# A change to a kernel

A Trainium2 kernel in Tile. Each change is traced through the code before it is run; then its result is given, and at the end why.

## The inputs

From the reference program:

~~~python
kernel_name = 'mk_cond_resid_d4_seqx_r4_21c2b9'
~~~

The reference program's inputs, by name, type and shape:

~~~text
x: float32 [8, 256, 512]
cond_2048: float32 [8, 512]
L0_cond_Wq: float32 [256, 256]
L0_cond_Wo: float32 [256, 256]
L1_cond_W_emb: float32 [512, 1024]
L1_cond_b_emb: float32 [1024]
L1_cond_g_norm: float32 [512]
L1_cond_W_qkv: float32 [512, 1536]
L1_cond_g_q: float32 [32]
L1_cond_g_k: float32 [32]
L1_cond_W_out: float32 [512, 512]
L2_cond_coupling: float32 [512, 512]
L2_cond_bias: float32 [512]
L3_cond_W_ih: float32 [512, 1536]
L3_cond_W_hh: float32 [512, 1536]
L3_cond_b_ih: float32 [1536]
L3_cond_b_hh: float32 [1536]
~~~

## The kernel

This version passes the check below.

~~~python
import math
from contextlib import ExitStack
import concourse.bass as bass
from concourse import mybir
from concourse.masks import make_identity
from concourse._compat import with_exitstack
F32 = mybir.dt.float32
AF = mybir.ActivationFunctionType
ALU = mybir.AluOpType
AX = mybir.AxisListType
PSUM = bass.MemoryType.PSUM
P = 128
B, T, D = 8, 256, 512
NJ = D // P
def attention(ctx, tc, cst, x, cond, wqT, woT, w_emb, b_emb, g_norm, w_qkv, g_q, g_k, w_out, follow):
    nc = tc.nc
    ident = cst["ident"]
    condT = cst["condT"]
    NEG = 1e30
    EPS = 1e-6
    DH = 32
    SC = 1.0 / math.sqrt(DH)
    U = 8
    wp = ctx.enter_context(tc.tile_pool(name="a_w", bufs=1))
    big = ctx.enter_context(tc.tile_pool(name="a_big", bufs=1))
    two = ctx.enter_context(tc.tile_pool(name="a_two", bufs=2))
    sm = ctx.enter_context(tc.tile_pool(name="a_sm", bufs=6))
    first = ExitStack()
    fone = first.enter_context(tc.tile_pool(name="a_fone", bufs=1, side="right"))
    ftwo = first.enter_context(tc.tile_pool(name="a_ftwo", bufs=2, side="right"))
    ps_s = ctx.enter_context(tc.tile_pool(name="a_ps_s", bufs=6, space=PSUM))
    ps_c = ctx.enter_context(tc.tile_pool(name="a_ps_c", bufs=1, space=PSUM))
    def bank(shape, name):
        return ps_s.tile(shape, F32, tag="s", name=name)
    def line(name):
        return sm.tile([P, D], F32, tag="line", name=name, bufs=6)
    dram = ctx.enter_context(tc.tile_pool(name="a_dram", bufs=1, space=bass.MemoryType.DRAM))
    x2d = {}
    xs, mks = {}, {}
    def load(b):
        xs[b] = two.tile([P, 2, D], F32, tag="x", name=f"x_{b}", bufs=4)
        nc.sync.dma_start(xs[b], x[b].rearrange("(k p) t -> p k t", p=P))
        mks[b] = fone.tile([P, D], F32, tag="mk", name=f"mk_{b}", bufs=2)
        nc.sync.dma_start(mks[b], cond[b].partition_broadcast(P))
    wq_sb = fone.tile([P, 2, 256], F32, name="wq_sb")
    with tc.manual_schedule():
        nc.sync.dma_start(wq_sb, wqT.rearrange("(k p) e -> p k e", p=P))
        load(0)
        cst["rest"]()
        vec = wp.tile([12, P], F32, name="vec")
        nc.sync.dma_start(vec[0:8, :], b_emb.rearrange("(f p) -> f p", p=P))
        nc.sync.dma_start(vec[8:12, :], g_norm.rearrange("(f p) -> f p", p=P))
        gq_sb = wp.tile([P, 1], F32, name="gq_sb")
        gk_sb = wp.tile([P, 1], F32, name="gk_sb")
        for i in range(4):
            nc.sync.dma_start(gq_sb[32 * i : 32 * i + 32, :], g_q.unsqueeze(1))
            nc.sync.dma_start(gk_sb[32 * i : 32 * i + 32, :], g_k.unsqueeze(1))
        wemb = [
            two.tile([P, 2 * D], F32, tag=tag, name=f"wemb_{k}", bufs=bufs)
            for k, (tag, bufs) in enumerate((("qT", 1), ("kT", 1), ("vt", 2), ("vt", 2)))
        ]
        for k in range(NJ):
            nc.sync.dma_start(wemb[k], w_emb[k * P : (k + 1) * P, :])
        load(1)
        wo_sb = fone.tile([P, 2, 256], F32, name="wo_sb")
        nc.sync.dma_start(wo_sb, woT.rearrange("(k p) e -> p k e", p=P))
        wqkv_sb = wp.tile([P, NJ, 3 * D], F32, name="wqkv_sb")
        nc.sync.dma_start(wqkv_sb, w_qkv.rearrange("(k p) f -> p k f", p=P))
        wout_sb = wp.tile([P, NJ, D], F32, name="wout_sb")
        nc.sync.dma_start(wout_sb, w_out.rearrange("(k p) f -> p k f", p=P))
    gqs = wp.tile([P, 1], F32, name="gqs")
    mhalf = wp.tile([P, 16], F32, name="mhalf")
    nc.vector.memset(mhalf, -0.5)
    ones = wp.tile([P, P], F32, name="ones")
    nc.vector.memset(ones, 1.0)
    negT = wp.tile([P, NJ, B], F32, name="negT")
    nc.vector.tensor_scalar(negT, condT, NEG, -NEG, ALU.mult, ALU.add)
    mxp0 = [fone.tile([P, NJ, P], F32, name=f"mxp0_{i}") for i in range(2)]
    mxp1 = wp.tile([P, 2, P], F32, name="mxp1")
    for t in (*mxp0, mxp1):
        nc.vector.memset(t, 0.0)
    G = wp.tile([P, NJ, B], F32, name="G")
    shift = wp.tile([P, NJ, B], F32, name="shift")
    vecT = wp.tile([P, 12], F32, name="vecT")
    ssT = wp.tile([P, 8, B], F32, name="ssT")
    def modulation():
        nc.vector.tensor_scalar_mul(gqs, gq_sb, SC)
        pv = bank([P, 28], "pvs")
        nc.tensor.transpose(pv, cst["vecs"], ident[0:28, 0:28])
        nc.vector.tensor_copy(cst["vecS"], pv)
        pv = bank([P, 12], "pv")
        nc.tensor.transpose(pv, vec, ident[0:12, 0:12])
        nc.vector.tensor_copy(vecT, pv)
        pe = bank([P, 8, B], "pe")
        for f in range(8):
            for k in range(NJ):
                nc.tensor.matmul(
                    pe[:, f, :],
                    lhsT=wemb[k][:, f * P : (f + 1) * P],
                    rhs=condT[:, k, :],
                    start=(k == 0),
                    stop=(k == NJ - 1),
                )
        nc.vector.tensor_tensor(ssT, pe, vecT[:, 0:8].unsqueeze(2).to_broadcast([P, 8, B]), ALU.add)
        nc.vector.tensor_scalar_add(G, ssT[:, 0:NJ, :], 1.0)
        nc.vector.tensor_tensor(G, G, vecT[:, 8:12].unsqueeze(2).to_broadcast([P, NJ, B]), ALU.mult)
        nc.vector.tensor_copy(shift, ssT[:, NJ:8, :])
        for c in range(NJ):
            nc.vector.tensor_add(wout_sb[:, c, c * P : (c + 1) * P], wout_sb[:, c, c * P : (c + 1) * P], ident)
    def values(pc, half, v, exs):
        for k in range(2 * len(exs)):
            for h in range(4):
                nc.tensor.matmul(
                    pc[32 * h : 32 * h + 32, half, :],
                    lhsT=v(k, h) if half == 0 else ones[:, 0:DH],
                    rhs=exs[k // 2][h][:, k % 2, :],
                    start=(k == 0),
                    stop=(k == 2 * len(exs) - 1),
                )
    def weigh(pc, out, n):
        r = sm.tile([P, 256], F32, tag="r", name=f"r_{n}", bufs=2)
        nc.vector.reciprocal(r, pc[:, 1, :])
        nc.vector.tensor_mul(out, pc[:, 0, :], r)
    qms, qtoks, means, scs, bcs, pc0s, ctxTs = {}, {}, {}, {}, {}, {}, {}
    def project(b, e):
        if e == 0:
            qms[b] = ftwo.tile([P, 2, D], F32, tag="qm", name=f"qm_{b}")
            qtoks[b] = ftwo.tile([P, NJ, 256], F32, tag="qtok", name=f"qtok_{b}")
        ps = bank([P, D], f"psq_{b}_{e}")
        for k in range(2):
            nc.tensor.matmul(
                ps, lhsT=wq_sb[:, k, e * P : (e + 1) * P], rhs=xs[b][:, k, :], start=(k == 0), stop=(k == 1)
            )
        nc.vector.tensor_mul(qms[b][:, e, :], ps, mks[b])
        qt = line(f"qt_{b}_{e}")
        means[b, e] = sm.tile([P, 1], F32, tag="mean", name=f"mean_{b}_{e}")
        nc.scalar.activation(qt, ps, AF.Identity, accum_out=means[b, e])
        nc.gpsimd.tensor_scalar_mul(means[b, e], means[b, e], -1.0 / D)
        return qt
    def project_out(b, e, qt):
        pt = bank([P, NJ, P], f"ptq_{b}_{e}")
        for c in range(NJ):
            nc.tensor.transpose(pt[:, c, :], qt[:, c * P : (c + 1) * P], ident)
        nc.scalar.copy(qtoks[b][:, :, e * P : (e + 1) * P], pt)
    def scores0(b, e, kc):
        qm = qms[b]
        ss = [bank([P, D], f"s0_{b}_{e}_{kc}_{h}") for h in range(4)]
        for h in range(4):
            r = 32 * h
            nc.tensor.matmul(
                ss[h], lhsT=qm[r : r + 32, e, kc * P : (kc + 1) * P], rhs=qm[r : r + 32, e, :], start=True, stop=True
            )
        sc = ftwo.tile([P, 4, D], F32, tag="sc", name=f"sc_{b}_{e}_{kc}", bufs=6)
        for h in range(4):
            nc.scalar.copy(sc[:, h, :], ss[h])
        scs[b, e, kc] = sc
    def maxima0(b, e, qc):
        nc.vector.tensor_reduce(
            mxp0[e].rearrange("p q (h i) -> p q h i", i=32)[:, qc, :, 0], scs[b, e, qc], AX.X, ALU.max
        )
    def rows0(b, e):
        pt = bank([P, NJ, P], f"pm0_{b}_{e}")
        for qc in range(NJ):
            nc.tensor.transpose(pt[:, qc, :], mxp0[e][:, qc, :], ident)
        mrow = ftwo.tile([P, D], F32, tag="mrow", name=f"mrow0_{b}_{e}", bufs=1)
        nc.scalar.copy(mrow, pt.rearrange("p q n -> p (q n)"))
        bc = bcs[b, e] = ftwo.tile([P, 4, D], F32, tag="bc", name=f"bc_{b}_{e}")
        row = dram.tile([4, D], F32, tag="row", name=f"row_{b}_{e}", bufs=2)
        nc.sync.dma_start(row, mrow.rearrange("(h i) n -> h i n", i=32)[:, 0, :])
        nc.sync.dma_start(bc, row.rearrange("h n -> (h n)").partition_broadcast(P).rearrange("p (h n) -> p h n", h=4))
    def weights0(b, e, kc):
        sc = scs[b, e, kc]
        nc.vector.tensor_sub(sc, sc, bcs[b, e])
        nc.scalar.activation(sc, sc, AF.Exp, bias=negT[:, kc, b : b + 1], scale=SC)
    def values0(b, e, kc):
        if kc == 0:
            if e == 0:
                ctxTs[b] = fone.tile([P, 2, D], F32, tag="ctxT", name=f"ctxT_{b}")
            pc0s[b, e] = [ps_c.tile([P, D], F32, tag=f"c{i}", name=f"pc0_{b}_{e}_{i}") for i in range(2)]
        sc = scs.pop((b, e, kc))
        for half in range(2):
            for h in range(4):
                o = e * P + h * DH
                nc.tensor.matmul(
                    pc0s[b, e][half][32 * h : 32 * h + 32, :],
                    lhsT=qtoks[b][:, kc, o : o + DH] if half == 0 else ones[:, 0:DH],
                    rhs=sc[:, h, :],
                    start=(kc == 0),
                    stop=(kc == NJ - 1),
                )
    def weigh0(b, e):
        fill = ftwo.tile([P, D], F32, tag="fill", name=f"fill_{b}_{e}", bufs=1)
        nc.gpsimd.tensor_scalar(fill, mks[b], -1.0, means[b, e], ALU.add, ALU.mult)
        cx = ctxTs[b][:, e, :]
        pv, pn = pc0s[b, e]
        for i in range(2):
            t = slice(256 * i, 256 * i + 256)
            r = sm.tile([P, 256], F32, tag="r", name=f"r_0_{b}_{e}_{i}", bufs=2)
            nc.vector.reciprocal(r, pn[:, t])
            nc.vector.scalar_tensor_tensor(cx[:, t], r, 1e30, pv[:, t], ALU.min, ALU.mult)
        nc.gpsimd.tensor_tensor(cx, cx, mks[b], ALU.mult)
        nc.gpsimd.tensor_tensor(cx, cx, fill, ALU.add)
    def masked_out(b):
        for m in range(2):
            ps = bank([P, D], f"pso_{b}_{m}")
            for k in range(2):
                nc.tensor.matmul(
                    ps, lhsT=wo_sb[:, k, m * P : (m + 1) * P], rhs=ctxTs[b][:, k, :], start=(k == 0), stop=(k == 1)
                )
            nc.vector.tensor_add(xs[b][:, m, :], ps, xs[b][:, m, :])
    xhs, xnTs, qTs, kTs, vts, mrows1, exs1, oTs = {}, {}, {}, {}, {}, {}, {}, {}
    def normalize(b):
        ss = sm.tile([P, 2], F32, tag="ss", name=f"ss_{b}")
        xh = [line(f"xh_{b}_{m}") for m in range(2)]
        for m in range(2):
            nc.scalar.activation(xh[m], xs[b][:, m, :], AF.Square, accum_out=ss[:, m : m + 1])
        rr = sm.tile([P, 2], F32, tag="rr", name=f"rr_{b}")
        nc.gpsimd.tensor_scalar(rr, ss, 1.0 / D, EPS, ALU.mult, ALU.add)
        nc.gpsimd.tensor_tensor(rr, rr, mhalf[:, 0:2], ALU.pow)
        for m in range(2):
            nc.scalar.activation(xh[m], xs[b][:, m, :], AF.Copy, scale=rr[:, m : m + 1])
        xhs[b] = xh
    def modulate(b):
        xnT = xnTs[b] = big.tile([P, NJ, 256], F32, tag="xnT", name=f"xnT_{b}")
        xh = xhs[b]
        for c2 in range(2):
            pt = bank([P, 2, 256], f"ptx_{b}_{c2}")
            for i in range(2):
                c = 2 * c2 + i
                for m in range(2):
                    nc.tensor.transpose(pt[:, i, m * P : (m + 1) * P], xh[m][:, c * P : (c + 1) * P], ident)
            for i in range(2):
                c = 2 * c2 + i
                nc.scalar.activation(
                    xnT[:, c, :], pt[:, i, :], AF.Identity, bias=shift[:, c, b : b + 1], scale=G[:, c, b : b + 1]
                )
    def qkv(b, part, m):
        n = f"{b}_{m}_{part}"
        ps = bank([P, D], f"psqkv_{n}")
        for c in range(NJ):
            nc.tensor.matmul(
                ps,
                lhsT=xnTs[b][:, c, m * P : (m + 1) * P],
                rhs=wqkv_sb[:, c, part * D : (part + 1) * D],
                start=(c == 0),
                stop=(c == NJ - 1),
            )
        if part == 2:
            if m == 0:
                vts[b] = two.tile([P, 2, D], F32, tag="vt", name=f"vt_{b}", bufs=2)
            nc.scalar.copy(vts[b][:, m, :], ps)
            return None
        sq = line(f"sq_{n}")
        nc.scalar.activation(sq, ps, AF.Square)
        qr = line(f"qr_{n}")
        nc.scalar.copy(qr, ps)
        return sq, qr
    def qkv_norm(b, part, m, sq, qr):
        n = f"{b}_{m}_{part}"
        s16 = sm.tile([P, 16], F32, tag="s16", name=f"s16_{n}")
        nc.vector.tensor_reduce(s16, sq.rearrange("p (h d) -> p h d", d=DH), AX.X, ALU.add)
        r16 = sm.tile([P, 16], F32, tag="r16", name=f"r16_{n}")
        nc.gpsimd.tensor_scalar(r16, s16, 1.0 / DH, EPS, ALU.mult, ALU.add)
        nc.gpsimd.tensor_tensor(r16, r16, mhalf[:, 0:16], ALU.pow)
        nc.gpsimd.tensor_tensor(
            qr.rearrange("p (h d) -> p h d", d=DH),
            qr.rearrange("p (h d) -> p h d", d=DH),
            r16.unsqueeze(2).to_broadcast([P, 16, DH]),
            ALU.mult,
        )
    def qkv_out(b, part, m, qr):
        pt = bank([P, NJ, P], f"ptqk_{b}_{m}_{part}")
        for c in range(NJ):
            nc.tensor.transpose(pt[:, c, :], qr[:, c * P : (c + 1) * P], ident)
        ts, tag, g = ((qTs, "qT", gqs), (kTs, "kT", gk_sb))[part]
        if m == 0:
            ts[b] = two.tile([P, NJ, 256], F32, tag=tag, name=f"{tag}_{b}", bufs=1)
        nc.scalar.activation(ts[b][:, :, m * P : (m + 1) * P], pt, AF.Copy, scale=g)
    def maxima1(b, c):
        qT, kT = qTs[b], kTs[b]
        ss = [bank([P, 2, 256], f"n1_{b}_{c}_{h}") for h in range(4)]
        for qc in range(2):
            for h in range(4):
                r = 32 * h
                nc.tensor.matmul(
                    ss[h][:, qc, :],
                    lhsT=qT[r : r + 32, c, qc * P : (qc + 1) * P],
                    rhs=kT[r : r + 32, c, :],
                    start=True,
                    stop=True,
                )
        for h in range(4):
            nc.vector.tensor_reduce(mxp1[:, :, 32 * h], ss[h], AX.X, ALU.max)
    def rows1(b, c):
        pt = bank([P, 2, P], f"pm1_{b}_{c}")
        for qc in range(2):
            nc.tensor.transpose(pt[:, qc, :], mxp1[:, qc, :], ident)
        mrows1[b, c] = two.tile([P, 256], F32, tag="mrow1", name=f"mrow1_{b}_{c}")
        nc.scalar.activation(mrows1[b, c], pt.rearrange("p q n -> p (q n)"), AF.Copy, scale=-1.0)
    def weights1(b, c):
        qT, kT, mrow = qTs[b], kTs[b], mrows1[b, c]
        ss = [bank([P, 2, 256], f"s1_{b}_{c}_{h}") for h in range(4)]
        for i in range(2):
            for h in range(4):
                r = 32 * h
                nc.tensor.matmul(
                    ss[h][:, i, :],
                    lhsT=kT[r : r + 32, c, i * P : (i + 1) * P],
                    rhs=qT[r : r + 32, c, :],
                    start=True,
                    stop=False,
                )
            for h in range(4):
                r = 32 * h
                nc.tensor.matmul(
                    ss[h][:, i, :], lhsT=ones[r : r + 1, :], rhs=mrow[r : r + 1, :], start=False, stop=True
                )
        exs1[b, c] = []
        for h in range(4):
            ex = sm.tile([P, 2, 256], F32, tag="ex1", name=f"ex1_{b}_{c}_{h}", bufs=4)
            nc.scalar.activation(ex, ss[h], AF.Exp)
            exs1[b, c].append(ex)
    def values1(b, c):
        if c == 0:
            oTs[b] = big.tile([P, NJ, 256], F32, tag="oT", name=f"oT_{b}")
        pc = bank([P, 2, 256], f"pc1_{b}_{c}")
        for half in range(2):
            values(pc, half, lambda k, h: vts[b][:, k, c * P + h * DH : c * P + (h + 1) * DH], [exs1[b, c]])
        weigh(pc, oTs[b][:, c, :], f"1_{b}_{c}")
    def modulated_out(b, m):
        n = f"{b}_{m}"
        ps = bank([P, D], f"psx2_{n}")
        for c in range(NJ):
            nc.tensor.matmul(
                ps, lhsT=oTs[b][:, c, m * P : (m + 1) * P], rhs=wout_sb[:, c, :], start=(c == 0), stop=(c == NJ - 1)
            )
        x2 = line(f"x2_{n}")
        nc.vector.tensor_tensor(
            x2.rearrange("p (m j i) -> p j m i", j=NJ, m=NJ),
            ps.rearrange("p (j m i) -> p j m i", j=NJ, m=NJ),
            xs[b][:, m, :].rearrange("p (j m i) -> p j m i", j=NJ, m=NJ),
            ALU.add,
        )
        return x2
    def modulated_turn(b, m, x2):
        pt = bank([P, NJ, P], f"ptx2_{b}_{m}")
        for j in range(NJ):
            nc.tensor.transpose(pt[:, j, :], x2[:, j * P : (j + 1) * P], ident)
        if "x2T" in cst:
            nc.scalar.copy(cst["x2T"][:, :, b, m * P : (m + 1) * P], pt)
            return
        o = line(f"x2o_{b}_{m}")
        nc.scalar.copy(o, pt.rearrange("p j n -> p (j n)"))
        x2d[b, m] = dram.tile([P, D], F32, name=f"x2d_{b}_{m}")
        nc.sync.dma_start(x2d[b, m], o)
    PARTS = ((2, 0), (2, 1), (1, 0), (1, 1), (0, 0), (0, 1))
    norms, parts, HEADS, OUT = [], {}, [], []
    for b in range(B):
        per = 2 if b >= B - 2 else 1
        norms.append(U * b + U + (2 if b == B - 1 else 3))
        start = norms[b] + (2 if b != B - 2 else 3)
        for i, part in enumerate(PARTS):
            parts.setdefault(start + i // per, []).append((b, *part))
        HEADS.append(start + len(PARTS) // per)
        OUT.append(HEADS[b] + 6)
    def at(g, rel, n=1):
        b, r = divmod(g - rel, U)
        return (b, r) if 0 <= b < B and r < n else None
    def heads(g, rel):
        for b in range(B):
            if 0 <= g - HEADS[b] - rel < NJ:
                return b, g - HEADS[b] - rel
        return None
    left = {}
    def leave(kind):
        for key in [k for k in left if k[0] == kind]:
            yield *key[1:], left.pop(key)
    with tc.manual_schedule():
        for g in range(-5, OUT[-1] + 3):
            for a in leave("qt"):
                project_out(*a)
            if g == OUT[-1] + 2:
                cst["soon"]()
            for a in leave("x2"):
                modulated_turn(*a)
            if g - 1 in norms:
                modulate(norms.index(g - 1))
            if a := at(g, 2, U):
                values0(a[0], a[1] // 4, a[1] % 4)
            if a := at(g, -4, U):
                scores0(a[0], a[1] // 4, a[1] % 4)
            if a := at(g, 1, U):
                weights0(a[0], a[1] // 4, a[1] % 4)
            for a in leave("qkv"):
                qkv_out(*a)
            if a := at(g, -5, 2):
                left["qt", a[0], a[1]] = project(*a)
            if a := at(g, U + 2):
                masked_out(a[0])
            if g == 4:
                modulation()
            if g in norms:
                normalize(norms.index(g))
            made = [(part, qkv(*part)) for part in parts.get(g, ())]
            for b in range(B):
                if g - OUT[b] in (0, 1):
                    left["x2", b, g - OUT[b]] = modulated_out(b, g - OUT[b])
            if a := heads(g, 1):
                rows1(*a)
            if a := heads(g, 0):
                maxima1(*a)
            if a := at(g, -4, U):
                maxima0(a[0], a[1] // 4, a[1] % 4)
            for part, lines in made:
                if lines:
                    qkv_norm(*part, *lines)
                    left["qkv", *part] = lines[1]
            if a2 := heads(g, 2):
                values1(*a2)
            if a2 := heads(g, 1):
                weights1(*a2)
            if (a2 := at(g, 2, U)) and a2[1] % 4 == 3:
                weigh0(a2[0], a2[1] // 4)
            if a and a[1] % 4 == 3:
                rows0(a[0], a[1] // 4)
            if (a2 := at(g, -7)) and a2[0] > 1:
                load(a2[0])
            if g == U * B + 2:
                first.close()
                follow()
                for (b, m), d in x2d.items():
                    nc.sync.dma_start(
                        cst["x2T"][:, :, b, m * P : (m + 1) * P], d.rearrange("p (j n) -> p j n", j=NJ)
                    )
def scan_weights(pool, nc, cT, w_ih, w_hh):
    tiles = []
    for name, w in (("cT", cT), ("wih", w_ih), ("whh", w_hh)):
        t = pool.tile([P, NJ, w.shape[1]], F32, name=f"{name}_sb")
        for j in range(NJ):
            nc.sync.dma_start(t[32 * j : 32 * j + 32], w.rearrange("(j m i) n -> j i m n", j=NJ, m=NJ)[j])
        tiles.append(t if w.shape[1] == D else t.rearrange("p m (g n) -> p m g n", n=D))
    return tiles
def scans(ctx, tc, cst, bias, b_ih, b_hh, x2T, out):
    nc = tc.nc
    condS = cst["condS"]
    DT, EPSL, ALPHA, BETA, CLAMP = 0.01, 0.08, 0.7, 0.8, 20.0
    A1, A2, A6 = 0.5 * DT, DT, DT / 6.0
    OFF = ALPHA / BETA
    aE = A1 * EPSL
    LM = aE * BETA
    IC = (A1, A1, A2, A6)
    LIN = (1.0 + A1, A1, A2, 1.0 / 3.0 + A6)
    CUB = tuple(c / 3.0 for c in IC)
    WP = (
        -A1,
        -A1 + A1 * LM,
        -A2 + A2 * LM * (1.0 - LM),
        -A6 + A6 * 2.0 * LM * (1.0 - LM + LM * LM),
    )
    EQ = (
        (),
        (1.0 - A1 * aE,),
        (1.0 + A2 * LM * aE, -A2 * aE),
        (
            -1.0 / 3.0 - A6 * 2.0 * LM * LM * aE,
            1.0 / 3.0 + A6 * 2.0 * LM * aE,
            2.0 / 3.0 - A6 * 2.0 * aE,
        ),
    )
    PP = 1.0 - A6 * EPSL * BETA * (
        1.0 + 2.0 * (1.0 - LM) + 2.0 * (1.0 - LM + LM * LM) + 1.0 - 2.0 * LM * (1.0 - LM + LM * LM)
    )
    PQ = (
        A6 * EPSL * (1.0 - BETA * (2.0 * aE - 2.0 * LM * aE + 2.0 * LM * LM * aE)),
        A6 * EPSL * (2.0 - BETA * (2.0 * aE - 2.0 * LM * aE)),
        A6 * EPSL * (2.0 - BETA * 2.0 * aE),
        A6 * EPSL,
    )
    wp = ctx.enter_context(tc.tile_pool(name="s_w", bufs=1))
    st = ctx.enter_context(tc.tile_pool(name="s_st", bufs=3))
    tmp = ctx.enter_context(tc.tile_pool(name="s_tmp", bufs=3))
    chp = ctx.enter_context(tc.tile_pool(name="s_ch", bufs=4))
    two = ctx.enter_context(tc.tile_pool(name="s_two", bufs=2))
    psp = ctx.enter_context(tc.tile_pool(name="s_ps", bufs=1, space=PSUM))
    def rows(j):
        return slice(32 * j, 32 * j + 32)
    cT_sb, wih_sb, whh_sb = cst["weights"]
    vecT = cst["vecS"]
    US = (A1, A1, A2, A6)
    stt = nc.vector.scalar_tensor_tensor
    TS = 4
    LAG = 2 * TS - 1
    US_CH = 16
    HM = NJ // 2
    us, x3T = {}, {}
    def tanh_half(src, half, n):
        tT = tmp.tile([P, HM, B], F32, tag=f"tT{half}", name=f"tT{half}_{n}")
        nc.scalar.activation(tT, src[:, half * HM : (half + 1) * HM, :], AF.Tanh)
        return tT
    q, tT = condS, cst["tanh"]
    ic_ps = [psp.tile([P, P], F32, name=f"ic{i}") for i in range(2)]
    for t in ic_ps:
        nc.vector.memset(t, 0.0)
    ubias = wp.tile([P, 4, NJ], F32, name="ubias")
    for s in range(4):
        nc.vector.tensor_scalar(ubias[:, s, :], vecT[:, 0:NJ], US[s], -US[s] * OFF, ALU.mult, ALU.add)
    p = st.tile([P, NJ, B], F32, tag="p", name="p_init")
    nc.vector.tensor_scalar_add(p, condS, -OFF)
    W = tmp.tile([P, 5, NJ, B], F32, tag="W", name="W_init")
    for s in range(4):
        stt(W[:, s], p, WP[s], ubias[:, s, :].unsqueeze(2).to_broadcast([P, NJ, B]), ALU.mult, ALU.add)
    nc.vector.tensor_scalar_mul(W[:, 4], p, PP)
    for s in range(4):
        stt(W[:, s], x2T[:, :, :, 0], US[s], W[:, s], ALU.mult, ALU.add)
    pg_ps = psp.tile([P, P], F32, name="pg")
    gi_ps = psp.tile([P, 3, P], F32, name="gi")
    idle_ps = psp.tile([P, P], F32, name="idle")
    hqs = psp.tile([P, 2, NJ, B], F32, name="hqs")
    sqmm = psp.tile([P, 2, 2, NJ, B], F32, name="sqmm")
    own = psp.tile([P, 8, NJ, B], F32, name="own")
    tr, nn1, tn, hm = (own[:, i] for i in range(4))
    pgt = own[:, 4:8].rearrange("p m a b -> p m (a b)")
    hzs = [wp.tile([P, NJ, 120], F32, name=f"hz{i}") for i in range(3)]
    gbias = wp.tile([P, 12, 32], F32, name="gbias")
    gis = [wp.tile([P, 16, 32], F32, name=f"gis{i}") for i in range(3)]
    def gru_init(part):
        if part < 3:
            nc.gpsimd.memset(hzs[part], 0.0)
        if part == 3:
            nc.gpsimd.tensor_copy(state3(hzs[0]), condS.unsqueeze(2).to_broadcast([P, NJ, 3, B]))
        if part in (4, 5, 6):
            nc.gpsimd.tensor_copy(
                gis[part - 4][:, 8:12, :], vecT[:, NJ + 20 : NJ + 24].unsqueeze(2).to_broadcast([P, 4, 32])
            )
        if part in (7, 8, 9):
            g = 4 * (part - 7)
            nc.gpsimd.tensor_copy(
                gbias[:, g : g + 4, :], vecT[:, NJ + g : NJ + g + 4].unsqueeze(2).to_broadcast([P, 4, 32])
            )
        if part in (7, 8):
            nc.gpsimd.tensor_tensor(
                gbias[:, g : g + 4, :],
                gbias[:, g : g + 4, :],
                vecT[:, NJ + 12 + g : NJ + 16 + g].unsqueeze(2).to_broadcast([P, 4, 32]),
                ALU.add,
            )
    def state3(hz):
        return hz.rearrange("p k (g x) -> p k g x", x=40)[:, :, :, 0:B]
    def drive(c, s, m):
        if (s, m) == (0, 0):
            us[c] = two.tile([P, US_CH, 4, NJ, B], F32, tag="us", name=f"us_{c}")
        nc.scalar.activation(
            us[c][:, :, s, m, :].rearrange("p t b -> p b t"),
            x2T[:, m, :, c * US_CH : (c + 1) * US_CH],
            AF.Identity,
            bias=ubias[:, s, m : m + 1],
            scale=US[s],
        )
    def scaled(x, coefs):
        c = tmp.tile([P, 4, NJ, B], F32, tag="cx", name="cx", bufs=4)[:, 0 : len(coefs)]
        for i, f in enumerate(coefs):
            nc.scalar.activation(c[:, i], x, AF.Copy, scale=f)
        return c
    def linear_p(t, pt):
        x = tmp.tile([P, 5, NJ, B], F32, tag="W", name=f"W_{t}")
        c = scaled(pt, WP)
        nc.gpsimd.tensor_tensor(x[:, 0:4], c, us[t // US_CH][:, t % US_CH], ALU.add)
        nc.scalar.activation(x[:, 4], pt, AF.Copy, scale=PP)
        return x
    def take(i, x):
        c = scaled(x, [EQ[s][i] for s in range(i + 1, 4)] + [PQ[i]])
        nc.gpsimd.tensor_tensor(W[:, i + 1 : 5], W[:, i + 1 : 5], c, ALU.add)
    def coupling(tT, ps):
        for k in range(NJ):
            for j in range(NJ):
                nc.tensor.matmul(
                    ps[32 * j : 32 * j + B, :],
                    lhsT=tT[k // HM][:, k % HM, :],
                    rhs=cT_sb[:, k, j * P : (j + 1) * P],
                    start=(k == 0),
                    stop=(k == NJ - 1),
                )
    INPUTS = (((0, 0, 3), (1, 0, 1)), ((1, 1, 3), (2, 0, 2)), ((2, 2, 3), (3, 0, 3)), ())
    def input_gates(c, part):
        for k, g0, g1 in INPUTS[part]:
            for j in range(NJ):
                nc.tensor.matmul(
                    gi_ps[rows(j), g0:g1, :],
                    lhsT=x3T[c][:, k, :],
                    rhs=wih_sb[:, k, g0:g1, j * P : (j + 1) * P],
                    start=(k == 0),
                    stop=(k == NJ - 1),
                )
    def input_gate_out(c, g):
        x = tmp.tile([P, NJ, 32], F32, tag="git", name=f"git_{c}_{g}", bufs=2)
        nc.vector.transpose(x.rearrange("p m n -> p (m n)"), gi_ps[:, g, :])
        d = 4 * g if g < 2 else 12
        nc.gpsimd.tensor_tensor(gis[c % 3][:, d : d + 4, :], x, gbias[:, 4 * g : 4 * g + 4, :], ALU.add)
    FILL = ((), ((0, 0, 2),), ((0, 2, 3), (1, 0, 3), (2, 0, 1)), ((2, 1, 3), (3, 0, 3)))
    def gru_products(tau, s):
        for k, g0, g1 in FILL[s]:
            for g in range(g0, g1):
                for j in range(NJ):
                    nc.tensor.matmul(
                        pg_ps[rows(j), :],
                        lhsT=hzs[tau % 3][:, k, 32 * g : 32 * g + 32],
                        rhs=whh_sb[:, k, g, j * P : (j + 1) * P],
                        start=((k, g) == (0, 0)),
                        stop=((k, g) == (NJ - 1, 2)),
                    )
    gru = {}
    def of_step(tau):
        return slice(B * (tau % TS), B * (tau % TS) + B)
    def gru_1(tau):
        nc.vector.transpose(pgt.rearrange("p m n -> p (m n)"), pg_ps)
        v = tmp.tile([P, 12, B], F32, tag="v", name=f"v_{tau}", bufs=2)
        nc.vector.tensor_add(
            v.rearrange("p (g m) b -> p g m b", m=NJ),
            pgt.rearrange("p m (g b) -> p g m b", b=B)[:, 0:3],
            gis[tau // TS % 3].rearrange("p (g m) n -> p g m n", m=NJ)[:, 0:3, :, of_step(tau)],
        )
        nc.scalar.activation(tr, v[:, 0:4, :], AF.Tanh, scale=0.5)
        tz = tmp.tile([P, NJ, B], F32, tag="tz", name=f"tz_{tau}", bufs=2)
        nc.scalar.activation(tz, v[:, 4:8, :], AF.Tanh, scale=0.5)
        z = tmp.tile([P, NJ, B], F32, tag="z", name=f"z_{tau}", bufs=2)
        nc.gpsimd.tensor_scalar(z, tz, 0.5, 0.5, ALU.mult, ALU.add)
        zh = tmp.tile([P, NJ, B], F32, tag="zh", name=f"zh_{tau}", bufs=2)
        nc.gpsimd.tensor_tensor(zh, z, hzs[tau % 3][:, :, 0:B], ALU.mult)
        z1 = tmp.tile([P, NJ, B], F32, tag="z1", name=f"z1_{tau}", bufs=2)
        nc.gpsimd.tensor_scalar(z1, tz, -0.5, 0.5, ALU.mult, ALU.add)
        gru.update(v=v, zh=zh, z1=z1)
    def gru_2(tau):
        stt(nn1, tr, 1.0, gru["v"][:, 8:12, :], ALU.add, ALU.mult)
        nn = tmp.tile([P, NJ, B], F32, tag="nn", name=f"nn_{tau}", bufs=2)
        stt(nn, nn1, 0.5, gis[tau // TS % 3][:, 12:16, of_step(tau)], ALU.mult, ALU.add)
        nc.scalar.activation(tn, nn, AF.Tanh)
    def gru_3():
        nc.vector.tensor_mul(hm, tn, gru["z1"])
    def gru_4(tau):
        hz = hzs[(tau + 1) % 3]
        nc.vector.tensor_tensor(
            state3(hz),
            hm.unsqueeze(2).to_broadcast([P, NJ, 3, B]),
            gru["zh"].unsqueeze(2).to_broadcast([P, NJ, 3, B]),
            ALU.add,
        )
        x = x3T[tau // TS][:, :, of_step(tau)]
        nc.gpsimd.tensor_tensor(x, x, hz[:, :, 0:B], ALU.add)
    def write_out(c):
        o = two.tile([P, NJ, 32], F32, tag="o", name=f"o_{c}")
        nc.vector.transpose(o.rearrange("p m n -> p (m n)"), x3T[c].rearrange("p m n -> p (m n)"))
        for j in range(NJ):
            nc.sync.dma_start(
                out[:, c * TS : (c + 1) * TS, j * P : (j + 1) * P].rearrange("b t n -> t b n"),
                o[rows(j)].rearrange("p m n -> p (m n)"),
            )
    def keep_warm(rounds):
        for k in range(rounds):
            for j in range(NJ):
                nc.tensor.matmul(
                    idle_ps[32 * j : 32 * j + B, :],
                    lhsT=condS[:, k, :],
                    rhs=cT_sb[:, k, j * P : (j + 1) * P],
                    start=True,
                    stop=True,
                )
    with tc.manual_schedule():
        made = []
        for t in range(T + LAG + 1):
            osc = t < T
            tau = t - LAG
            prod, cell = 0 <= tau < T, 1 <= tau <= T
            inp = TS <= t < T + TS
            c, part = t // TS - 1, t % TS
            if osc:
                if t % TS == 0:
                    x3T[t // TS] = chp.tile([P, NJ, 32], F32, tag="x3T", name=f"x3T_{t // TS}")
                qs = q
            for s in range(4):
                n = f"{t}_{s}"
                ic = ic_ps[s % 2]
                if osc:
                    coupling(tT, ic)
                if inp and s == 0:
                    input_gates(c, part)
                if t < T + LAG and (not prod or s == 0) and not (inp and s == 0 and INPUTS[part]):
                    keep_warm(2)
                if not osc and t < T + LAG and s == 3:
                    keep_warm(2)
                if osc:
                    sq, mm, hq = sqmm[:, 0, s % 2], sqmm[:, 1, s % 2], hqs[:, s % 2]
                    nc.scalar.activation(sq, qs, AF.Square, scale=math.sqrt(CUB[s]))
                if cell and s == 0:
                    gru_1(tau - 1)
                if cell and s == 1:
                    gru_2(tau - 1)
                if osc:
                    if s == 3:
                        stt(W[:, 4], qs, PQ[3], W[:, 4], ALU.mult, ALU.add)
                        p = st.tile([P, NJ, B], F32, tag="p", name=f"p_{t}")
                        nc.vector.tensor_scalar(p, W[:, 4], CLAMP - OFF, -CLAMP - OFF, ALU.min, ALU.max)
                    stt(mm, sq, LIN[s], qs, ALU.subtract, ALU.mult)
                if cell and s == 1:
                    gru_3()
                if osc:
                    nc.vector.tensor_sub(hq, W[:, s], mm)
                if cell and s == 1:
                    gru_4(tau - 1)
                if prod:
                    gru_products(tau, s)
                if osc:
                    if s < 3:
                        take(s, qs)
                    if s == 2 and t // US_CH + 1 < T // US_CH:
                        drive(t // US_CH + 1, t % US_CH // NJ, t % NJ)
                    if t == 0 and s < 3:
                        for i in range(*((0, 5), (5, 10), (10, 16))[s]):
                            drive(0, i // NJ, i % NJ)
                    if 0 < t < TS and s > 0:
                        gru_init(3 * t - 3 + s - 1)
                    if t == TS and s == 1:
                        gru_init(9)
                    if s == 3 and t + 1 < T:
                        W_next = linear_p(t + 1, p)
                if s == 3:
                    now, made = made, []
                    if cell and (tau - 1) % TS == TS - 1:
                        made.append((tau - 1) // TS)
                    if not osc:
                        now, made = now + made, []
                    for x in now:
                        write_out(x)
                if inp and (part, s) in ((2, 2), (2, 3), (3, 2)):
                    input_gate_out(c, {(2, 2): 0, (2, 3): 1, (3, 2): 2}[part, s])
                if osc:
                    qn = tmp.tile([P, NJ, B], F32, tag="qn", name=f"qn_{n}", bufs=4)
                    tTn = []
                    for half in range(2):
                        m2 = slice(half * HM, (half + 1) * HM)
                        icT = tmp.tile([P, HM, 32], F32, tag=f"icT{half}", name=f"icT{half}_{n}", bufs=2)
                        nc.vector.transpose(icT.rearrange("p m n -> p (m n)"), ic[:, half * 64 : half * 64 + 64])
                        stt(qn[:, m2, :], icT[:, :, 0:B], IC[s], hq[:, m2, :], ALU.mult, ALU.add)
                        if s < 3 or t + 1 < T:
                            tTn.append(tanh_half(qn, half, n))
                    tT = tTn
                    qs = qn
            if osc:
                q = st.tile([P, NJ, B], F32, tag="q", name=f"q_{t}")
                nc.gpsimd.tensor_scalar(q, qs, CLAMP, -CLAMP, ALU.min, ALU.max)
                if t + 1 < T:
                    W = W_next
                x = x3T[t // TS][:, :, of_step(t)]
                nc.gpsimd.tensor_tensor(x, x2T[:, :, :, t], q, ALU.add)
@with_exitstack
def tile_kernel(
    ctx: ExitStack, tc, x, cond, wqT, woT, w_emb, b_emb, g_norm, w_qkv, g_q, g_k, w_out, cT, bias, w_ih, w_hh, b_ih, b_hh, out
):
    nc = tc.nc
    cp = ctx.enter_context(tc.tile_pool(name="const", bufs=1))
    ident = cp.tile([P, P], F32, name="ident")
    make_identity(nc, ident)
    condT = cp.tile([P, NJ, B], F32, name="condT")
    condS = cp.tile([P, NJ, B], F32, name="condS")
    vecS = cp.tile([P, 28], F32, name="vecS")
    with tc.tile_pool(name="first", bufs=1) as fp, tc.tile_pool(name="first_ps", bufs=1, space=PSUM) as fps:
        cond_sb = fp.tile([B, D], F32, name="cond_sb")
        nc.sync.dma_start(cond_sb, cond)
        pc = fps.tile([P, NJ, B], F32, name="pc")
        for j in range(NJ):
            nc.tensor.transpose(pc[:, j, :], cond_sb[:, j * P : (j + 1) * P], ident[0:B, 0:B])
        nc.vector.tensor_copy(condT, pc)
        cond_p = fp.tile([B, D], F32, name="cond_p")
        nc.vector.tensor_copy(
            cond_p.rearrange("b (m j i) -> b j m i", j=NJ, m=NJ), cond_sb.rearrange("b (j m i) -> b j m i", j=NJ, m=NJ)
        )
        pc2 = fps.tile([P, NJ, B], F32, name="pc2")
        for m in range(NJ):
            nc.tensor.transpose(pc2[:, m, :], cond_p[:, m * P : (m + 1) * P], ident[0:B, 0:B])
        nc.vector.tensor_copy(condS, pc2)
    vec = cp.tile([28, P], F32, name="vecs")
    def rest():
        for r, v in ((0, bias), (4, b_ih), (16, b_hh)):
            for g in range(v.shape[0] // D):
                nc.sync.dma_start(
                    vec[r + 4 * g : r + 4 * g + 4, :].rearrange("m (j i) -> m j i", j=NJ),
                    v[g * D : (g + 1) * D].rearrange("(j m i) -> m j i", j=NJ, m=NJ),
                )
    tanh = cp.tile([P, 2, NJ // 2, B], F32, name="tanh0")
    def soon():
        nc.scalar.activation(tanh, condS.rearrange("p (s m) b -> p s m b", s=2), AF.Tanh)
        cst["tanh"] = [tanh[:, half] for half in range(2)]
    cst = {"soon": soon, "ident": ident, "condT": condT, "condS": condS, "vecS": vecS, "vecs": vec, "rest": rest}
    with ExitStack() as a:
        def follow():
            pool = ctx.enter_context(tc.tile_pool(name="s_weights", bufs=1, side="right", reuse_waits="tile"))
            cst["weights"] = scan_weights(pool, nc, cT, w_ih, w_hh)
            cst["x2T"] = pool.tile([P, NJ, B, T], F32, name="x2T")
        attention(a, tc, cst, x, cond, wqT, woT, w_emb, b_emb, g_norm, w_qkv, g_q, g_k, w_out, follow)
    with ExitStack() as s:
        scans(s, tc, cst, bias, b_ih, b_hh, cst["x2T"], out)
_INS = [
    ("x", False),
    ("cond_2048", False),
    ("L0_cond_Wq", True),
    ("L0_cond_Wo", True),
    ("L1_cond_W_emb", False),
    ("L1_cond_b_emb", False),
    ("L1_cond_g_norm", False),
    ("L1_cond_W_qkv", False),
    ("L1_cond_g_q", False),
    ("L1_cond_g_k", False),
    ("L1_cond_W_out", False),
    ("L2_cond_coupling", True),
    ("L2_cond_bias", False),
    ("L3_cond_W_ih", False),
    ("L3_cond_W_hh", False),
    ("L3_cond_b_ih", False),
    ("L3_cond_b_hh", False),
]
def kernel(**inputs):
    import numpy as np
    import concourse.bacc as bacc
    import concourse.tile as tile
    from concourse.bass_utils import run_bass_kernel_spmd
    nc = bacc.Bacc("TRN2", target_bir_lowering=False, num_devices=1)
    arrays, args = {}, []
    for name, transposed in _INS:
        a = np.asarray(inputs[name])
        a = np.ascontiguousarray(a.T if transposed else a)
        arrays[f"in_{name}"] = a
        args.append(nc.dram_tensor(f"in_{name}", a.shape, mybir.dt.from_np(a.dtype), kind="ExternalInput").ap())
    args.append(nc.dram_tensor("out_0", (B, T, D), F32, kind="ExternalOutput").ap())
    with tile.TileContext(nc) as tc:
        tile_kernel(tc, *args)
    r = run_bass_kernel_spmd(nc, [arrays], core_ids=[0])
    return r.results[0]["out_0"]
~~~

## The check

Each version is built for the chip and then run in the instruction-level simulator with its race detector on. The run must end, and the outputs must be finite and agree with the reference within bounds. A version can fail by a data race, a semaphore race, a deadlock, NaN or inf, wrong values, a read of memory that it has not written, or a refusal by the build. The simulator fills memory that was never written with NaN and refuses most reads of bytes that still belong to an earlier tile. Tile gives a tile its slot at its first write; tiles of one tag take their slots in the order in which the code first writes them, while other ready work may be reordered; a deadlock over slots is found when the kernel is built.

## Change 1, to the kernel above

~~~diff
--- before.py
+++ after.py
@@ -354,7 +354,7 @@
         x2d[b, m] = dram.tile([P, D], F32, name=f"x2d_{b}_{m}")
         nc.sync.dma_start(x2d[b, m], o)
     PARTS = ((2, 0), (2, 1), (1, 0), (1, 1), (0, 0), (0, 1))
-    norms, parts, HEADS, OUT = [], {}, [], []
+    norms, parts, HEADS, OUT, BEHIND = [], {}, [], [], []
     for b in range(B):
         per = 2 if b >= B - 2 else 1
         norms.append(U * b + U + (2 if b == B - 1 else 3))
@@ -363,6 +363,7 @@
             parts.setdefault(start + i // per, []).append((b, *part))
         HEADS.append(start + len(PARTS) // per)
         OUT.append(HEADS[b] + 6)
+        BEHIND.append(1)
     def at(g, rel, n=1):
         b, r = divmod(g - rel, U)
         return (b, r) if 0 <= b < B and r < n else None
@@ -391,6 +392,8 @@
                 scores0(a[0], a[1] // 4, a[1] % 4)
             if a := at(g, 1, U):
                 weights0(a[0], a[1] // 4, a[1] % 4)
+            if (a := at(g, 2, U)) and a[1] % 4 == 3:
+                weigh0(a[0], a[1] // 4)
             for a in leave("qkv"):
                 qkv_out(*a)
             if a := at(g, -5, 2):
@@ -403,25 +406,28 @@
                 normalize(norms.index(g))
             made = [(part, qkv(*part)) for part in parts.get(g, ())]
             for b in range(B):
-                if g - OUT[b] in (0, 1):
-                    left["x2", b, g - OUT[b]] = modulated_out(b, g - OUT[b])
-            if a := heads(g, 1):
-                rows1(*a)
-            if a := heads(g, 0):
-                maxima1(*a)
-            if a := at(g, -4, U):
-                maxima0(a[0], a[1] // 4, a[1] % 4)
+                if g - OUT[b] in (0, BEHIND[b]):
+                    m = int(g > OUT[b])
+                    left["x2", b, m] = modulated_out(b, m)
             for part, lines in made:
                 if lines:
                     qkv_norm(*part, *lines)
                     left["qkv", *part] = lines[1]
+            if a := heads(g, 1):
+                rows1(*a)
+            a, a1 = at(g, -4, U), heads(g, 0)
+            last = a and a[1] % 4 == 3
+            if last:
+                maxima0(a[0], a[1] // 4, 3)
+            if a1:
+                maxima1(*a1)
             if a2 := heads(g, 2):
                 values1(*a2)
             if a2 := heads(g, 1):
                 weights1(*a2)
-            if (a2 := at(g, 2, U)) and a2[1] % 4 == 3:
-                weigh0(a2[0], a2[1] // 4)
-            if a and a[1] % 4 == 3:
+            if a and not last:
+                maxima0(a[0], a[1] // 4, a[1] % 4)
+            if last:
                 rows0(a[0], a[1] // 4)
             if (a2 := at(g, -7)) and a2[0] > 1:
                 load(a2[0])
~~~

### Trace

1. The hunks, in order.
   - `BEHIND` is a new Python list; `BEHIND.append(1)` runs once per batch. No memory.
   - `weigh0` moves from after `weights1` to between `weights0` and `qkv_out`. It touches PSUM c0/c1, tags `r` (2 slots) and `fill` (1), plus `ctxT`, `mks` and `means`.
   - The test for `modulated_out` becomes `g - OUT[b] in (0, BEHIND[b])` with `m = int(g > OUT[b])`. It touches tag `line`, one bank, `xs[b]`, `oTs[b]`, `wout_sb` and keys of `left`.
   - `qkv_norm` moves ahead of `rows1`, and touches `s16`, `r16`, `sq`, `qr`.
   - `maxima0` for chunk 3 now runs between `rows1` and `maxima1`; chunks 0 to 2 run after `weights1`. It touches `mxp0` and `sc`.
   - `rows0` is now guarded by `last`.

2. Does the output index still cover both halves? For b=0: `norms`=11, start=13, HEADS=19, OUT=25. At g=25, the difference 0 is in (0,1) and m=int(25>25)=0; at g=26, m=1. For b=6: norms 59, start 62, per 2, HEADS 65, OUT 71. For b=7: norms 66, start 68, HEADS 71, OUT 77, so g=77 gives m=0 and g=78 gives m=1. The loop ends at g=79 and turns the last `x2` there. The schedule is identical to before.

3. Is `weigh0` now ahead of its producers? At b=0, e=0, chunk 3 falls at g=2+3=5. In that trip `values0(0,0,3)` is written first and carries `stop=(kc == NJ - 1)`, then `weights0`, then `weigh0`. The c0 and c1 sums are complete in code order, and Tile orders the VectorE reads after the TensorE writes. `means[0,0]` comes from `project` at g=-5. At b=7, e=1, g=56+2+7=65; `values0(7,1,3)` is earlier in that trip. All producers precede.

4. Does moving `weigh0` leave a consumer or slot wrong? `masked_out(b)` runs at g=8b+10, while `weigh0(b,1)` runs at 8b+9, so both `ctxT` halves are written first. `ctxTs[b]` is first written by `weigh0(b,0)` at 8b+5; its single slot's last reader is `masked_out(b-1)` at 8b+2, already behind. The next writes to c0/c1 come from `values0` one trip after each `weigh0`. That bank handoff has its release earlier in code.

5. What of `mks`, with 2 slots? `load(b)` runs at g=8b-7, and the slot holds `mks[b-2]`, last read by `weigh0(b-2,1)` at 8(b-2)+9=8b-7. For b=2 both are at g=9: `weigh0(0,1)` sits mid-trip and `load(2)` near the end, so the reader still comes before the new writer in code. The DMA therefore waits on the release and the read happens first. `mean` has 6 slots and two per batch: `means[b,1]` is read last at 8b+9, by which time only b+1's two have been added (8b+3, 8b+4).

6. Does the `r` tag cycle badly? `weigh0` takes two `r` tiles, and `weigh` in `values1` takes one later in the trip. In each, the `reciprocal` write and its reading op are adjacent on VectorE. With 2 slots, each new tile's predecessor has all its readers earlier in code. `fill` has one slot, with the write by `nc.gpsimd.tensor_scalar(fill, ...)` and its read at the end of the same call. No cycle is available.

7. Does `qkv_norm` ahead of `rows1` break line reuse? `made` holds `sq` and `qr` from `qkv`, already written by ScalarE in this trip. `qkv_norm` allocates only `s16` and `r16` (6 slots; at most two parts a trip in b=6 and 7). Its last reads of `sq` only move earlier. `qkv_out` reads `qr` in the next trip through `left`. Order preserved.

8. Could `maxima0` after `weights1` read a lost score tile? `scores0(0,0,0)` runs at g=-4 and writes `sc`; `maxima0` for that chunk runs later in g=-4. `weights0` alters the same `sc` in place only at g=8b+1=1, five trips later. The tag has 6 slots: score i+6 is allocated at the trip of `values0` for i (for i=0, g=2), and `values0` precedes `scores0` there. The late read is inside the tile's life.

9. Is `rows0` fed by all four maxima? For b=0, e=0: chunks 0, 1, 2 are reduced at g=-4, -3, -2 and chunk 3 at g=-1, where `last` is True and `maxima0(..., 3)` precedes `rows0` in that trip. For e=1 the trips are g=0 to 3. At b=7 they end at g=59. `a` is not rebound after `a, a1 = ...`, since the later lookups use `a2`; with `a` None, `last` is None and both branches skip. `bcs[0,0]` made at g=-1 is first used by `weights0` at g=1. Complete.

10. Is `mxp1` clobbered before being transposed? `rows1(b,c)` at HEADS+1+c still precedes `maxima1(b,c+1)` in that trip: at g=20, `rows1(0,0)` and then `maxima1(0,1)`. `weights1(0,0)` at g=20 reads `mrows1[0,0]` written above it. `rows1`'s read is ahead of the overwrite, and Tile tracks that WAR.

11. Can the six `s` banks deadlock under the new VectorE order? `weigh0`, `qkv_norm` and `maxima0` allocate no bank, so the TensorE allocation order `pm1`, four `n1`, `pc1`, four `s1`, `pm0` is unchanged. The n1 readers wait behind chunk-3 `maxima0`, which waits on ScalarE copies of `scores0` from earlier in the same trip; those copies depend on nothing later. `weigh` and the non-last `maxima0` likewise depend only on earlier code. Every wait points backwards in code order, which leaves no cycle.

12. Are pool closings safe? `first.close()` is at g=66. The last `weigh0` is at 65, `masked_out(7)` is earlier within 66, and the last `maxima0` is at 59. Every `fone`/`ftwo` access precedes the close.

13. Are moved operands legal? GpSimd in `weigh0` touches only `mks`, `means`, `fill` and `cx`, all SBUF; VectorE reads PSUM. The Trainium skill (PSUM page) bars GpSimd from PSUM and allows one PSUM tensor input per VectorE instruction; `scalar_tensor_tensor` has only `pv` in PSUM. Nothing new in operand form.

14. Weighing: no trip gives a read before its write or a release later than a reuse. The riskiest moved access is chunk 3's `maxima0` beside `rows0`, closed by `if last: maxima0(a[0], a[1] // 4, 3)` standing ahead of `rows0` in the same trip. The change is a reordering of VectorE and GpSimd work, expected to give the same values and to pass.

Verdict before the run: it passes the check (chance of passing: 95 in 100).

### Result

The version passed the check.

## Why change 1 passed

A near version deadlocked:

~~~text
DeadlockException: Deadlock detected!
Tile x_4_1694 (needed by I-1695, InstDMACopy from kernel.py::42) is waiting for a slot of tag 'x' of pool 'a_two' (bufs=4); all of that tag's slots are held by x_0_122, x_1_154, x_2_628, x_3_1005.
If the tiles on a line above must be live at the same time, raise bufs= for their tag or give some of them another tag.
  line 839, in kernel: with tile.TileContext(nc) as tc:
~~~

From that version to this one:

~~~diff
--- before.py
+++ after.py
@@ -364,5 +364,5 @@
         HEADS.append(start + len(PARTS) // per)
         OUT.append(HEADS[b] + 6)
-        BEHIND.append(2 if per == 1 else 1)
+        BEHIND.append(1)
     def at(g, rel, n=1):
         b, r = divmod(g - rel, U)
~~~

The riskiest place is tag `x` (`bufs=4`). `load(4)` runs at g=25, from `at(g, -7)`, and needs the slot of `xs[0]`. The last reader of `xs[0]` is the `tensor_tensor` of `modulated_out(0, 1)`. With `OUT[0]` = 25 and `BEHIND.append(1)`, that runs at g=26, later in the code than the load, so the load waits on a forward release. This is harmless: the first reader of `xs[4]`, `project(4, 0)`, runs at g=27 (`at(g, -5, 2)`), behind the matmuls of `modulated_out(0, 1)` in TensorE's order. Batches 1 to 3 repeat it: loads at 33, 41 and 49, releases at 34, 42 and 50, projects at 35, 43 and 51.

The near version's `2 if per == 1 else 1` puts `modulated_out(0, 1)` at g=27, where `project` stands earlier in the same trip. The matmuls of `project` wait for `x_4`, `x_4` waits for `x_0`, and `x_0` waits for matmuls queued behind `project`. The message names `x_4_1694` waiting with `x_0_122` among the holders; that the other side is `project(4, 0)` is likely, since it is not named. The rule comes from the code's order under `manual_schedule()` and from the message: if the last reader of the slot that a new tile needs waits for work on the engine of the new tile's first reader, that work must stand ahead of that first reader in engine order. The build found that deadlock, so no program existed.

On a chip. No chip run of this version is shown, and a pass in the simulator leaves that open.

The trace in hindsight. The forecast was right, but tag `x` was never tested. Step 2 came nearest: it fixed `modulated_out(0, 1)` at g=26 and kept the old schedule, which is what holds.

Step 11 is false: "Every wait points backwards in code order". `load(4)` at g=25 waits for `modulated_out(0, 1)` at g=26, a forward wait; loads 5, 6 and 7 do the same.

Step 14 is false: "no trip gives a read before its write or a release later than a reuse". The slot of `x_0` is claimed at 25 and released at 26; safety comes from `project(4, 0)` at 27. Its "riskiest moved access" is not the tight one.

The result settles the bank and `line` order doubts.

To carry over. When a change can shift the last reader of a rotating tile, compare its trip with the reload that claims the slot and with the first use of the reloaded tile: a release later than the reload is safe here only while the matmuls it waits for stand ahead of that use in engine order.
